# A change to a kernel

A Trainium2 kernel in raw Bass. Each change is traced through the code before it is run; then its result is given, and at the end why.

## The inputs

The reference program's inputs, by name, type and shape:

~~~text
x: float32 [32, 112, 256]
ctx_512: float32 [32, 375, 128]
g_xattn: float32 [1]
g_ffn: float32 [1]
L0_xattn_Wq: float32 [256, 1024]
L0_xattn_Wk: float32 [128, 1024]
L0_xattn_Wv: float32 [128, 1024]
L0_xattn_Wo: float32 [1024, 256]
L0_xattn_bo: float32 [256]
L0_ffn_router_w: float32 [256, 14]
L0_ffn_rms_w: float32 [14, 256]
L0_ffn_w1: float32 [14, 256, 512]
L0_ffn_w2: float32 [14, 512, 256]
L0_ffn_rms_w_s: float32 [2, 256]
L0_ffn_w1_s: float32 [2, 256, 512]
L0_ffn_w2_s: float32 [2, 512, 256]
~~~

## The kernel

This version passes the check below. Parts that the changes do not touch are left out, as marked.

~~~python
from contextlib import ExitStack
import numpy as np
import concourse.bass as bass
from concourse import mybir
ALU = mybir.AluOpType
ACT = mybir.ActivationFunctionType
F32 = mybir.dt.float32
F32R = mybir.dt.float32r
I32 = mybir.dt.int32
U32 = mybir.dt.uint32
AX = mybir.AxisListType.X
P = 128
B, N, D = 32, 112, 256
M, C = 375, 128
MC, MP = 3, 125
MW = M + 1
H, HD = 16, 64
PAIRS = B // 2
HW_ROW = D + 1
E, HID, TOPK, SHARED = 14, 512, 2, 2
TOK = B * N
# ... lines 22 to 29 left out
    eng.nop(nofuse=True)
def fuse_weights(nc, io, sb, banks, ctx):
    if True:
        def sem(name):
            return ctx.enter_context(nc.semaphore(name))
# ... lines 35 to 39 left out
        ident_ok, zeroed = sem("ident_ok"), sem("ident_zeroed")
        turned, turned_dve, turned_act = sem("weights_turned"), sem("turned_dve"), sem("turned_act")
# ... lines 42 to 49 stand in the diff
            sp.dma_start(wq[:], io["Wq"].rearrange("(k p) n -> p k n", p=P)).then_inc(w_in[1], 16)
            sp.dma_start(wv[:], io["Wv"]).then_inc(w_in[2], 16)
# ... lines 52 to 54 left out
            sp.dma_start(sb["bo"][:], io["bo"].partition_broadcast(N)).then_inc(bias_in, 16)
        def gpsimd(pool):
            nc.gpsimd.memset(sb["ident"][:], 0.0).then_inc(zeroed, 1)
# ... lines 58 to 68 stand in the diff
            pool.wait_ge(pad_ok, 4)
        def gpsimd_bias(pool):
            pool.wait_ge(bias_in, 16)
            pool.wait_ge(tanh_ok, 1)
            nc.gpsimd.tensor_scalar(sb["bo"][:], sb["bo"][:], sb["tanh_g"][0:N, 0:1], None, ALU.mult).then_inc(bias_ok, 1)
            pool.wait_ge(bias_ok, 1)
# ... lines 75 to 88 left out
                    last = nc.tensor.transpose(banks[i][:, j * P:(j + 1) * P], src, sb["ident"][:])
# ... lines 90 to 112 left out
        def scalar(act):
# ... lines 114 to 120 left out
            for i in range(16):
                act.wait_ge(fused, i + 1)
                scale = HD ** -0.5 if i < 8 else sb["tanh_g"][:, 0:1]
# ... lines 124 to 129 left out
        def vector(dve):
            dve.wait_ge(tanh_ok, 1)
            for i in range(16):
                dve.wait_ge(fused_hi, i + 1)
                scale = HD ** -0.5 if i < 8 else sb["tanh_g"][:, 0:1]
# ... lines 135 to 140 left out
    for at, parts in ((0, 2), (2 * HID, 4)):
# ... lines 142 to 144 left out
def attend(nc, io, sb, banks):
    with ExitStack() as ctx:
        def buf(name, shape, dt=F32):
            return ctx.enter_context(nc.sbuf_tensor(name, shape, dt))
        def sem(name):
            return ctx.enter_context(nc.semaphore(name))
# ... lines 151 to 163 left out
        for name, shape in (("wk", [P, H * HD]), ("wq", [P, 2, H * HD]), ("wv", [P, H * HD]), ("wo", [P, 8, D]),
                            ("wkT", [P, 8, P]), ("wqT", [P, 8, 2, P]), ("wvT", [P, 8, P])):
# ... lines 166 to 179 left out
        we_in = buf("we_in", [P, WSIZE])
        we = buf("we_split", [P, 2 * WSIZE], F32R)
# ... lines 182 to 188 stand in the diff
        h_stored = [sem(f"h_stored{b}") for b in range(2)]
        res_ready, kv_hi_ready, kv_lo_ready = sem("res_ready"), sem("kv_hi_ready"), sem("kv_lo_ready")
# ... lines 191 to 205 left out
        ident = sb["ident"]
# ... lines 207 to 234 left out
        block = ctx.enter_context(nc.Block())
# ... lines 236 to 241 left out
        def _(sp):
# ... lines 243 to 274 left out
            def store(bi, b):
                sp.wait_ge(h_ready, 2 * bi + 2)
                apart(sp)
                sp.dma_start(io["x2_rows"][bass.ds(bi * N, N)], x2[:, b, :]).then_inc(x_stored[b], 16)
                sp.dma_start(io["h_rows"][bass.ds(bi * N, N)], hrow[:, b, :]).then_inc(h_stored[b], 16)
# ... lines 280 to 282 left out
            for k in range(2):
                sp.dma_start(rms_all[:, :, k], io["rms_w"][:, k * P:(k + 1) * P].rearrange("e p -> p e"),
                             allow_slow_non_contiguous=True).then_inc(rms_landed, 16)
# ... lines 286 to 295 stand in the diff
                if not last:
# ... lines 297 to 307 left out
                if not first and not last:
# ... lines 309 to 325 stand in the diff
        @block.gpsimd
# ... lines 327 to 583 left out
        def _(dve):
# ... lines 585 to 610 left out
            def turned(p, s):
                dve.wait_ge(pT_hi, steps(p, s) + 1)
                at = (s // 4) % 2, slice(None), slice((s % 4) * N, (s % 4 + 1) * N)
# ... lines 614 to 699 left out
            ln2_stats(last, 1)
# ... lines 701 to 717 stand in the diff
def by_group(rows, g):
    return rows[4 * P * g:4 * P * (g + 1)].rearrange("(p t) d -> p t d", t=4)
def shared_hidden(nc, sb, g, e, j, bank):
    for n, (k, (w, h)) in enumerate((k, q) for k in range(2) for q in PRODUCTS):
        last = nc.tensor.matmul(bank[:, :], sb["w1s_" + w][:, e, k, j * P:(j + 1) * P], hT_of(sb, h, g)[:, k, :],
                                start=n == 0, stop=n == 5)
# ... lines 724 to 726 left out
        last = nc.tensor.matmul(bank[:, (t % 2) * D:(t % 2 + 1) * D], hid[h][:, e, j, t * P:(t + 1) * P],
                                sb["w2s_" + w][:, e, j, :], start=n == 0, stop=n == 11)
    return last
def front(nc, io, sb, banks, ctx):
    if True:
        def buf(name, shape, dt=F32):
            return ctx.enter_context(nc.sbuf_tensor("front_" + name, shape, dt))
        def sem(name):
            sb["sem_" + name] = ctx.enter_context(nc.semaphore("front_" + name))
            return sb["sem_" + name]
        h_in = [sb[f"h_in{g}"] for g in range(GROUPS)]
        w1_in, w2_in = sb["w1_in"], sb["w2_in"]
# ... lines 739 to 742 left out
        both, pos, scan = tie, prob, [logit, scan1]
        code_i = buf("code_i", [P, E], I32)
        code = buf("code", [P, E])
        rowmax = buf("rowmax", [P, TILES])
        rowsum = buf("rowsum", [P, TILES])
# ... lines 748 to 767 stand in the diff
        rw_landed, rw_hi, rw_lo = sem("rw_landed"), sem("rw_hi"), sem("rw_lo")
# ... lines 769 to 782 stand in the diff
        def sync(sp):
            def load_h(g):
                sp.dma_start(h_in[g][:], by_group(io["h_rows"], g)).then_inc(h_landed[g], 16)
            def load_weights(e):
                sp.dma_start(rms_s[:, e, :], io["rms_w_s"][e].rearrange("(k p) -> p k", p=P),
# ... lines 788 to 797 stand in the diff
            load_weights(0)
            for g in range(4, GROUPS):
# ... lines 800 to 817 stand in the diff
        def gpsimd(pool):
            nc.gpsimd.iota(code_i[:], pattern=[[-1, E]], base=E, channel_multiplier=0).then_inc(code_made, 1)
            nc.gpsimd.memset(ones[:], 1.0).then_inc(consts, 1)
            nc.gpsimd.memset(above[:], 1.0).then_inc(consts, 1)
            pool.wait_ge(consts, 2)
            nc.gpsimd.affine_select(out=above[:], in_=above[:], compare_op=ALU.is_ge, fill=0.0, base=-1,
                                    pattern=[[1, P]], channel_multiplier=-1).then_inc(consts, 1)
            nc.gpsimd.memset(smaller[:], 1.0).then_inc(consts, 1)
            pool.wait_ge(consts, 4)
# ... lines 827 to 847 stand in the diff
                if g >= 2:
# ... lines 849 to 888 left out
            def output(i):
                e = items[i][1]
                pe.wait_ge(hid_lo_ok, 4 * i + 4)
                for t in range(4):
                    if i > 0 and t % 2 == 0:
                        pe.wait_ge(acc_done, 4 * (i - 1) + t + 2)
# ... lines 895 to 897 left out
            def count_tokens():
                pe.wait_ge(consts, 3)
                pe.wait_ge(step, 1)
# ... lines 901 to 912 stand in the diff
            pe.wait_ge(acc_done, 4 * len(items))
        def weight_parts():
            for e in range(2):
                for k in range(2):
                    yield e, {q: sb["w1s_" + q][:, e, k, :] for q in ("hi", "lo")}, w1_in[:, e, k, :], rms_s[:, e, k:k + 1]
# ... lines 918 to 940 left out
        def vector(dve):
# ... lines 942 to 984 left out
            def gate_pick(k):
# ... lines 986 to 989 left out
                nc.vector.tensor_tensor(pick[k][:], codes, wide(first_code), ALU.is_equal).then_inc(gate, 1)
                if k == 0:
                    dve.wait_ge(gate, n + 2)
                    nc.vector.scalar_tensor_tensor(out=prob[:], in0=pick[0][:], scalar=-2.0, in1=prob[:], op0=ALU.mult,
                                                   op1=ALU.add).then_inc(gate, 1)
            def gate_weights():
                nc.vector.scalar_tensor_tensor(out=rowsum[:], in0=top[0][:], scalar=TOP_EPS, in1=top[1][:], op0=ALU.add,
                                               op1=ALU.add).then_inc(gate, 1)
# ... lines 998 to 1007 stand in the diff
                dve.wait_ge(consts, 6)
                nc.vector.tensor_copy(tile_f[:], tile_i[:]).then_inc(step, 1)
                nc.vector.memset(scan[0][:, 0:1, :], 0.0).then_inc(step, 1)
            def plan_count():
                dve.wait_ge(counted, 2)
                total = COUNT_BANK[1][:, 0:TILES * E].rearrange("p (t e) -> p t e", e=E)
                nc.vector.tensor_copy(scan[0][:, 1:TILES, :], total[:, 0:TILES - 1, :]).then_inc(step, 1)
# ... lines 1015 to 1046 left out
            def plan_slots():
                n = 24
                dve.wait_ge(step, n)
                for k in range(TOPK):
# ... lines 1051 to 1059 stand in the diff
                                        offset[0:1, :].unsqueeze(1).to_broadcast([1, SLOT_TILES, E]), ALU.is_ge
                                        ).then_inc(step, 1)
                nc.vector.tensor_scalar(free_f[:], offset[0:1, :], 1.0, None, ALU.add).then_inc(step, 1)
                dve.wait_ge(step, 29)
                nc.vector.tensor_reduce(owner[:], begun[:], AX, ALU.add).then_inc(step, 1)
# ... lines 1065 to 1096 left out
            def accumulate(i, t):
                g, e = items[i]
                if e == 0 and t == 0 and g in (0, 2):
                    dve.wait_ge(acc_landed[g > 1], 16 * (5 if g else 2))
                dve.wait_ge(o_done, 2 * i + t // 2 + 1)
                if e:
                    dve.wait_ge(acc_done, 4 * i + t - 3)
                out = O_BANK[t // 2][:, (t % 2) * D:(t % 2 + 1) * D]
                nc.vector.tensor_tensor(acc[:, 4 * g + t, :], out, acc[:, 4 * g + t, :], ALU.add).then_inc(acc_done, 1)
# ... lines 1106 to 1143 left out
            for t in range(4):
                accumulate(2, t)
            plan_owner()
            for i in range(4, len(items)):
                for j in range(4):
# ... lines 1149 to 1154 stand in the diff
        return {"sync": sync, "gpsimd": gpsimd, "tensor": tensor, "scalar": scalar, "vector": vector}
def load_experts(sp, io, sb, experts):
    for e in experts:
        sp.dma_start(sb["weights"][:, e % RING, :].bitcast(F32), io["w_split"][e]).then_inc(sb["w_landed"][e % RING], 16)
def routed_experts(nc, io, sb, banks, ctx):
    if True:
        def sem(name):
# ... lines 1162 to 1188 stand in the diff
            for e in range(RING):
                sp.wait_ge(sb["w_landed"][e % RING], 16 * (e // RING) + 16)
                sp.nop(nofuse=True).then_inc(w_ready, 1)
            for e in range(RING, E):
                gone = sp.value_load(free_at[0:1, e - RING + 1:e - RING + 2], min_val=1, max_val=SLOT_TILES + 1)
                sp.wait_ge(o_done, gone)
                apart(sp)
                load_experts(sp, io, sb, [e])
# ... lines 1197 to 1214 stand in the diff
            for k in range(2):
                last = nc.tensor.transpose(HT_BANK[b][:, k * P:(k + 1) * P], h_in[:, t % HB, k * P:(k + 1) * P],
                                           sb["ident"][:])
            last.then_inc(h_turned, 1)
        def tensor(pe):
# ... lines 1220 to 1233 left out
                    last = nc.tensor.transpose(T_BANK[b][:, j * P:(j + 1) * P], hs[:, b, j * P:(j + 1) * P], sb["ident"][:])
                last.then_inc(hid_turned, 1)
            def output(t, slot):
# ... lines 1237 to 1240 left out
                for j in range(4):
                    at = 4 * HID + 2 * j * D
                    nc.tensor.matmul(O_BANK[b][:, :], hidT["hi"][:, b, j, :], part(slot, at, 2 * D), start=j == 0,
                                     stop=j == 3, skip_group_check=True)
                for j in range(4):
                    at = 4 * HID + 2 * j * D
# ... lines 1247 to 1250 left out
            slots = {}
# ... lines 1252 to 1261 left out
        def scalar(act):
# ... lines 1263 to 1268 left out
            def silu(t):
# ... lines 1270 to 1273 left out
                nc.scalar.activation(hs[:, b, :], H_BANK[b][:, :], ACT.Silu).then_inc(silu_ready, 1)
            def hidden_hi(t):
# ... lines 1276 to 1278 left out
                    act.wait_ge(o_done, t)
                nc.scalar.copy(hidT["hi"][:, b, :, :], T_BANK[b][:, :].rearrange("p (j n) -> p j n", j=4)).then_inc(hidT_hi, 1)
# ... lines 1281 to 1290 stand in the diff
                    silu(t)
                if t + 1 < SLOT_TILES:
                    rows_hi(t + 1)
                if 1 <= t <= SLOT_TILES:
# ... lines 1295 to 1304 stand in the diff
            dve.wait_ge(w_ready, e + 1)
# ... lines 1306 to 1308 left out
        def vector(dve):
            def hidden_lo(t):
                b = t % 2
                dve.wait_ge(hidT_hi, t + 1)
                nc.vector.tensor_tensor(hidT["lo"][:, b, :, :], T_BANK[b][:, :].rearrange("p (j n) -> p j n", j=4),
# ... lines 1314 to 1322 stand in the diff
                if 1 <= t <= SLOT_TILES:
# ... lines 1324 to 1329 left out
def shared_after(nc, io, sb, banks, ctx):
    if True:
        def sem(name):
            return ctx.enter_context(nc.semaphore("after_" + name))
        hs, hid = sb["silu"], {q: sb["hid_" + q] for q in ("hi", "lo")}
        acc, y_all = sb["acc"], sb["y_all"]
        y_landed = [sem(f"y_landed{g}") for g in range(GROUPS)]
        y_added, out_stored = sem("y_added"), sem("out_stored")
        h_done, silu_done, hid_hi_ok, hid_lo_ok = sem("h_done"), sem("silu_done"), sem("hid_hi"), sem("hid_lo")
        o_done, acc_done = sem("o_done"), sem("acc_done")
# ... lines 1340 to 1345 stand in the diff
            for b, sent in enumerate(sb["y_sent"]):
                sp.wait_ge(sent, 16 * len(range(b, SLOT_TILES, len(sb["y_sent"]))))
            for g in order:
                for k in range(TOPK):
# ... lines 1350 to 1369 stand in the diff
                pe.wait_ge(hid_lo_ok, 4 * i + 4)
                if i >= 2:
                    pe.wait_ge(acc_done, 4 * (i - 2) + 4)
                for t in range(4):
                    last = shared_output(nc, sb, hid, e, t, O_BANK[2 * e + t // 2])
# ... lines 1375 to 1384 left out
        def scalar(act):
            for i, (g, e) in enumerate(items):
                for j in range(4):
# ... lines 1388 to 1390 left out
                    nc.scalar.activation(hs[:, j % 2, :], H_BANK[j][:, :], ACT.Silu).then_inc(silu_done, 1)
# ... lines 1392 to 1394 left out
                    nc.scalar.copy(hid["hi"][:, e, j, :], hs[:, j % 2, :]).then_inc(hid_hi_ok, 1)
# ... lines 1396 to 1409 stand in the diff
                for j in range(4):
# ... lines 1411 to 1418 stand in the diff
    with ExitStack() as ctx:
        sb["w_landed"] = [ctx.enter_context(nc.semaphore(f"place{i}_landed")) for i in range(RING)]
        def over(place, size, buffers):
            at = 0
            for name, shape, dt in buffers:
                sb[name] = nc.alloc_sbuf_tensor_at("over_" + name, shape, dt, offset=place + 4 * at)
                at += -(-int(np.prod(shape[1:])) // 8) * 8
            assert at <= size, (at, size)
# ... lines 1427 to 1446 stand in the diff
        second = routed_experts(nc, io, sb, banks, ctx)
        third = shared_after(nc, io, sb, banks, ctx)
        block = ctx.enter_context(nc.Block())
        @block.sync
# ... lines 1451 to 1465 left out
        @block.vector
        def _(dve):
# ... lines 1468 to 1474 stand in the diff
def build(nc, io):
    scratch(nc, io)
    with ExitStack() as ctx:
        def keep(name, shape, dt=F32):
            return ctx.enter_context(nc.sbuf_tensor("keep_" + name, shape, dt))
        sb = {n: keep(n, s, dt) for n, s, dt in KEPT}
        banks = [ctx.enter_context(nc.psum_tensor(f"bank{i}", [P, 512], F32)) for i in range(8)]
        with ExitStack() as ctx2:
# ... lines 1483 to 1485 left out
            attend(nc, io, sb, banks)
        for n, s, dt in MIX_BUFS:
# ... lines 1488 to 1504 stand in the diff
            ("w2s_hi", [P, SHARED, 4, D], F32R), ("w2s_lo", [P, SHARED, 4, D], F32R)]
# ... lines 1506 to 1513 left out
    arrays, io = {}, {}
# ... lines 1515 to 1517 left out
        io[short] = nc.dram_tensor("in_" + short, a.shape, mybir.dt.from_np(a.dtype), kind="ExternalInput").ap()
# ... lines 1519 to 1522 left out
~~~

## The check

Each version is built for the chip and then run in the instruction-level simulator with its race detector on. The run must end, and the outputs must be finite and agree with the reference within bounds. A version can fail by a data race, a semaphore race, a deadlock, NaN or inf, wrong values, a read of memory that it has not written, or a refusal by the build. The simulator fills memory that was never written with NaN and refuses most reads of bytes that still belong to an earlier tile. The race detector takes semaphore waits and drains, with what follows from them, as order. Queue order serves between TensorE's matmuls and transposes, except in the row-tile case below; on another engine it does not order a compute instruction's write after an earlier compute instruction's read, whatever the distance. It also counts as data races, when nothing orders them, two engines on one PSUM bank and 32-partition quadrant, reads included; two matmuls from different row tiles of one tiling mode into one bank and quadrant; and two Pool instructions in which different Q7 cores both read or both write the same 16 partitions, the cores being counted from each operand's start partition. A wait on an engine's compute instruction covers its earlier compute instructions. Most reads of SBUF or PSUM bytes last written under another tensor's name are refused, padding included.

## Change 1, to the kernel above

~~~diff
--- before.py
+++ after.py
@@ -42,8 +42,7 @@
         fused, fused_hi, fused_lo = sem("fused"), sem("fused_hi"), sem("fused_lo")
         sb["fused_lo"] = fused_lo
         tanh_ok, pad_ok = sem("tanh_ok"), sem("pad_ok")
-        bias_in, bias_ok, fill_ok = sem("bias_in"), sem("bias_ok"), sem("fill_ok")
-        sb["zeroed"], sb["fill_ok"] = zeroed, fill_ok
+        bias_in, bias_ok = sem("bias_in"), sem("bias_ok")
         groups = [(4 * i + par, 4 * i + par + 2) for i in range(4) for par in (0, 1)]
         def sync(sp):
             sp.dma_start(wk[:], io["Wk"]).then_inc(w_in[0], 16)
@@ -58,11 +57,6 @@
             pool.wait_ge(zeroed, 1)
             nc.gpsimd.affine_select(out=sb["ident"][:], in_=sb["ident"][:], compare_op=ALU.not_equal, fill=1.0,
                                     base=0, pattern=[[-1, P]], channel_multiplier=1).then_inc(ident_ok, 1)
-            nc.gpsimd.memset(sb["fill"][:], 0.0).then_inc(zeroed, 1)
-            nc.gpsimd.iota(sb["spare"][:], pattern=[[P, SLOT_TILES]], base=TOPK * TOK, channel_multiplier=1
-                           ).then_inc(fill_ok, 1)
-            pool.wait_ge(zeroed, 2)
-            pool.wait_ge(fill_ok, 1)
             for part in ("kvT_hi", "kvT_lo"):
                 for b in range(2):
                     nc.gpsimd.memset(sb[part][:, b, M:MW].bitcast(F32), 0.0).then_inc(pad_ok, 1)
@@ -182,7 +176,7 @@
         rms_e = buf("rms_e", [P, 2])
         rms_all = buf("rms_all", [P, E, 2])
         hrow = buf("hrow", [N, 2, HW_ROW])
-        x_landed, slots_filled = sem("x_landed"), sem("slots_filled")
+        x_landed = sem("x_landed")
         res_landed = [sem(f"res_landed{b}") for b in range(2)]
         kv_landed = [sem(f"kv_landed{b}") for b in range(2)]
         x_stored = [sem(f"x_stored{b}") for b in range(2)]
@@ -286,10 +280,6 @@
             load_kv(0, 1)
             load_res(0, 0)
             load_res(0, 1)
-            sp.wait_ge(sb["zeroed"], 2)
-            sp.wait_ge(sb["fill_ok"], 1)
-            empty = sb["fill"][:].unsqueeze(1).to_broadcast([P, SLOT_TILES, ROW])
-            sp.dma_start(io["sorted"].rearrange("(t p) d -> p t d", p=P), empty).then_inc(slots_filled, 16)
             load_x(1)
             def body(p, jobs):
                 first, last = isinstance(p, int) and p == 0, XT not in jobs
@@ -309,17 +299,12 @@
                     store_expert(p - 1)
                 store(2 * p, 0)
             body(0, FULL)
-            sp.wait_ge(slots_filled, 16)
-            spare_rows = io["sorted"].rearrange("(t p) d -> p t d", p=P)[:, :, D:D + 1]
-            sp.dma_start(spare_rows, sb["spare"][:].bitcast(F32).unsqueeze(2), allow_slow_non_contiguous=True
-                         ).then_inc(slots_filled, 16)
             with sp.Fori(1, PAIRS - 2) as p:
                 body(p, FULL)
             body(PAIRS - 2, FULL)
             body(PAIRS - 1, LAST)
             store(B - 1, 1)
             sp.wait_ge(we_stored, 16 * E)
-            sp.wait_ge(slots_filled, 32)
             for b in range(2):
                 sp.wait_ge(x_stored[b], 16 * PAIRS)
                 sp.wait_ge(h_stored[b], 16 * PAIRS)
@@ -701,17 +686,20 @@
             ln2_aggregate(last, 1)
             ln2_apply(last, 1)
 SHARED_BUFS = [("ident", [P, P], F32), ("tanh_g", [P, 2], F32), ("bo", [N, D], F32),
-               ("spare", [P, (TOK * TOPK + E * (P - 1)) // P], I32), ("kvT_hi", [P, 2, MW], F32R), ("kvT_lo", [P, 2, MW], F32R),
+               ("kvT_hi", [P, 2, MW], F32R), ("kvT_lo", [P, 2, MW], F32R),
                ("wqk_hi", [P, H, 2 * C], F32R), ("wqk_lo", [P, H, 2 * C], F32R),
                ("wvo_hi", [P, H, D], F32R), ("wvo_lo", [P, H, D], F32R)]
 TILES = TOK // P
 GROUPS = TILES // 4
 SLOT_TILES = (TOK * TOPK + E * (P - 1)) // P
-ROW = D + 2
 WSIZE = 2 * HID + 4 * D
 RING = 5
 BEFORE = 5
 COUNT_AFTER = 1
+COLS = TOPK * TILES
+CHUNK = 8
+CHUNKS = COLS // CHUNK
+CHUNKS_IN = {4: (0, 1), 5: (2, 3), 6: (4, 5), 7: (6,)}
 PRODUCTS = [("hi", "hi"), ("lo", "hi"), ("hi", "lo")]
 def hT_of(sb, q, g):
     return sb[f"hT_{q}{g}"]
@@ -748,20 +736,24 @@
         top = [buf(f"top{k}", [P, TILES]) for k in range(TOPK)]
         first_code = buf("first_code", [P, TILES])
         pick = [sb[f"pick{k}"] for k in range(TOPK)]
-        meta = buf("meta", [P, TILES, TOPK, 2])
+        weight_of = sb["weight_of"]
         ones, above, smaller, weighed = sb["ones"], sb["above"], sb["smaller"], sb["weighed"]
         count = buf("count", [P, E])
         count_i = buf("count_i", [P, E], I32)
         tiles = buf("tiles", [P, E])
         offset = buf("offset", [P, E])
-        slot_f = buf("slot_f", [P, TILES, TOPK])
-        slot = buf("slot", [P, TILES, TOPK], U32)
+        slot_f, slot_i = sb["slot_f"], sb["slot_i"]
+        tile_no, lane_no = sb["tile_no"], sb["lane_no"]
+        count_up_i, count_up = sb["count_up_i"], sb["count_up"]
+        place_i, place = [sb["place_i0"], sb["place_i1"]], [sb["place0"], sb["place1"]]
+        pad_i, pad_row = sb["pad_i"], sb["pad_row"]
+        block_f, from_f, to_f = sb["block_f"], sb["from_f"], sb["to_f"]
+        lane_hot, tile_hot, placed = sb["lane_hot"], sb["tile_hot"], sb["placed"]
         tile_i = sb["tile_i"]
         tile_f, begun, owner, round_ = sb["tile_f"], sb["begun"], sb["owner"], [sb["round0"], sb["round1"]]
         free_f = buf("free_f", [1, E])
         hs, hid = sb["silu"], {q: sb["hid_" + q] for q in ("hi", "lo")}
-        acc, rows = sb["acc"], sb["rows"]
-        RB = 4
+        acc = sb["acc"]
         h_landed = [sem(f"h_landed{g}") for g in range(GROUPS)]
         w_landed, rms_landed = [sem(f"ws_landed{e}") for e in range(SHARED)], sem("rms_landed")
         w_hi, w_lo = sem("ws_hi"), sem("ws_lo")
@@ -769,14 +761,14 @@
         turned, hT_hi, hT_lo = sem("turned"), sem("hT_hi"), sem("hT_lo")
         lt_done, lt_copied, l_turned, l_ready = sem("lt_done"), sem("lt_copied"), sem("l_turned"), sem("l_ready")
         code_made, gate, exp_done = sem("code_made"), sem("gate"), sem("exp_done")
-        consts, step, counted, meta_ok, slot_ok = sem("consts"), sem("step"), sem("counted"), sem("meta_ok"), sem("slot_ok")
+        consts, step, counted, weight_ok = sem("consts"), sem("step"), sem("counted"), sem("weight_ok")
+        nums_i, nums_ok = sem("nums_i"), sem("nums_ok")
+        lanes, tile_eq, hot_ok, hot_used = sem("lanes"), sem("tile_eq"), sem("hot_ok"), sem("hot_used")
+        decoded, rows_of_ok = sem("decoded"), sem("rows_of_ok")
         acc_landed = [sem(f"acc_landed{i}") for i in range(2)]
-        rows_landed = [sem(f"rows_landed{b}") for b in range(RB)]
-        rows_sent = [sem(f"rows_sent{b}") for b in range(RB)]
-        meta_set = sem("meta_set")
         h_done, silu_done, hid_hi_ok, hid_lo_ok = sem("h_done"), sem("silu_done"), sem("hid_hi"), sem("hid_lo")
         o_done, acc_done = sem("o_done"), sem("acc_done")
-        H_BANK, O_BANK, COUNT_BANK = banks[0:4], banks[4:6], banks[6:8]
+        H_BANK, O_BANK, COUNT_BANK, PLACE_BANK = banks[0:4], banks[4:6], banks[6:8], banks[7]
         TURN_BANK, LT_BANK, L_BANK = banks[0:4], banks[4:6], banks[6:8]
         items = [(g, e) for g in range(BEFORE) for e in range(SHARED)]
         GATE_END, PLAN_END = 19, 39
@@ -788,10 +780,6 @@
                              allow_slow_non_contiguous=True).then_inc(rms_landed, 16)
                 sp.dma_start(w1_in[:, e], io["w1_s"][e].rearrange("(k p) n -> p k n", p=P)).then_inc(w_landed[e], 16)
                 sp.dma_start(w2_in[:, e], io["w2_s"][e].rearrange("(j p) n -> p j n", p=P)).then_inc(w_landed[e], 16)
-            def load_rows(u):
-                two = by_group(io["h_rows"], u // 2)[:, 2 * (u % 2):2 * (u % 2) + 2, 0:D]
-                for k in range(TOPK):
-                    sp.dma_start(rows[:, u % RB, :, k, 0:D], two).then_inc(rows_landed[u % RB], 16)
             sp.dma_start(rw[:], io["router_w"].rearrange("(k p) e -> p k e", p=P)).then_inc(rw_landed, 16)
             for g in range(4):
                 load_h(g)
@@ -800,18 +788,12 @@
                 load_h(g)
             load_weights(1)
             sp.wait_ge(l_ready, GROUPS)
-            for g in range(BEFORE):
+            for g in range(GROUPS):
                 sp.dma_start(acc[:, 4 * g:4 * g + 4, :], by_group(io["x2_rows"], g)).then_inc(acc_landed[g > 1], 16)
-            sp.wait_ge(w_lo, 6)
-            for u in range(RB):
-                load_rows(u)
-            for g in range(BEFORE, GROUPS):
-                sp.dma_start(acc[:, 4 * g:4 * g + 4, :], by_group(io["x2_rows"], g)).then_inc(acc_landed[1], 16)
             sp.wait_ge(step, PLAN_END)
+            sp.wait_ge(nums_ok, 4)
+            sp.wait_ge(lanes, 4)
             load_experts(sp, io, sb, [0])
-            for u in range(RB, 2 * GROUPS):
-                sp.wait_ge(rows_sent[u % RB], 64 * (u // RB))
-                load_rows(u)
             for e in (1, 2):
                 sp.wait_ge(h_done, 16 * e)
                 load_experts(sp, io, sb, [e])
@@ -827,21 +809,16 @@
             nc.gpsimd.affine_select(out=smaller[:], in_=smaller[:], compare_op=ALU.is_ge, fill=0.0, base=-1,
                                     pattern=[[1, E], [-1, E]], channel_multiplier=0).then_inc(consts, 1)
             nc.gpsimd.iota(tile_i[:], pattern=[[1, SLOT_TILES]], base=0, channel_multiplier=0).then_inc(consts, 1)
-            for k in range(TOPK):
-                nc.gpsimd.iota(meta[:, :, k, 0].bitcast(I32), pattern=[[4 * P, GROUPS], [1, 4]], base=k * TOK,
-                               channel_multiplier=4).then_inc(meta_ok, 1)
-            pool.wait_ge(meta_ok, 2 + TOPK)
-            pool.wait_ge(slot_ok, 1)
-            for u in range(2 * GROUPS):
-                b = u % RB
-                pool.wait_ge(rows_landed[b], 32 * (u // RB) + 32)
-                nc.gpsimd.tensor_copy(rows[:, b, :, :, D:ROW], meta[:, 2 * u:2 * u + 2, :, :]).then_inc(meta_set, 1)
-                pool.wait_ge(meta_set, u + 1)
-                for t in range(2):
-                    for k in range(TOPK):
-                        at = slot[:, 2 * u + t, k:k + 1]
-                        nc.gpsimd.indirect_dma_start(io["sorted"], bass.IndirectOffsetOnAxis(ap=at, axis=0),
-                                                     rows[:, b, t, k, :], None).then_inc(rows_sent[b], 16)
+            nc.gpsimd.iota(count_up_i[:], pattern=[[1, P]], base=0, channel_multiplier=0).then_inc(nums_i, 1)
+            nc.gpsimd.iota(place_i[0][:].rearrange("p (g t) -> p g t", t=4), pattern=[[0, TOPK * GROUPS], [1, 4]], base=0,
+                           channel_multiplier=4).then_inc(nums_i, 1)
+            nc.gpsimd.iota(place_i[1][:].rearrange("p (g t) -> p g t", t=4), pattern=[[1, TOPK * GROUPS], [0, 4]], base=1,
+                           channel_multiplier=0).then_inc(nums_i, 1)
+            nc.gpsimd.iota(pad_i[:], pattern=[[P, SLOT_TILES]], base=TOPK * TOK, channel_multiplier=1).then_inc(nums_i, 1)
+            pool.wait_ge(nums_i, 4)
+            for made, whole in ((count_up, count_up_i), (place[0], place_i[0]), (place[1], place_i[1]), (pad_row, pad_i)):
+                nc.gpsimd.tensor_copy(made[:], whole[:]).then_inc(nums_ok, 1)
+            pool.wait_ge(nums_ok, 4)
         def tensor(pe):
             def turn(g):
                 pe.wait_ge(h_landed[g], 16)
@@ -901,12 +878,22 @@
                 for lhs, bank in ((above, COUNT_BANK[0]), (ones, COUNT_BANK[1])):
                     nc.tensor.matmul(bank[:, 0:TILES * E], lhs[:], both[:].rearrange("p t e -> p (t e)"), start=True,
                                      stop=True).then_inc(counted, 1)
+            def place_rows(c):
+                pe.wait_ge(hot_ok, 3 * c + 3)
+                for m in range(CHUNK):
+                    last = nc.tensor.matmul(PLACE_BANK[:, 0:2 * SLOT_TILES], lane_hot[:, c % 2, m, :],
+                                            tile_hot[:, c % 2, m, :, :].rearrange("p n t -> p (n t)"),
+                                            start=c == 0 and m == 0, stop=c == CHUNKS - 1 and m == CHUNK - 1,
+                                            skip_group_check=True)
+                last.then_inc(hot_used, 1)
             for i in range(len(items)):
                 hidden(i)
                 if i > 0:
                     output(i - 1)
                 if i == COUNT_AFTER:
                     count_tokens()
+                for c in CHUNKS_IN.get(i - 1, ()):
+                    place_rows(c)
             pe.wait_ge(silu_done, 4 * len(items))
             sb["turn_first_rows"](pe)
             output(len(items) - 1)
@@ -998,10 +985,9 @@
                 dve.wait_ge(gate, 18)
                 nc.vector.reciprocal(rowsum[:], rowsum[:]).then_inc(gate, 1)
                 dve.wait_ge(gate, GATE_END)
-                dve.wait_ge(meta_ok, 2)
                 for k in range(TOPK):
-                    nc.vector.scalar_tensor_tensor(out=meta[:, :, k, 1], in0=top[k][:], scalar=sb["tanh_g"][:, 1:2],
-                                                   in1=rowsum[:], op0=ALU.mult, op1=ALU.mult).then_inc(meta_ok, 1)
+                    nc.vector.scalar_tensor_tensor(out=weight_of[:, k, :], in0=top[k][:], scalar=sb["tanh_g"][:, 1:2],
+                                                   in1=rowsum[:], op0=ALU.mult, op1=ALU.mult).then_inc(weight_ok, 1)
             def plan_both():
                 dve.wait_ge(gate, 17)
                 nc.vector.tensor_tensor(both[:], pick[0][:], pick[1][:], ALU.add).then_inc(step, 1)
@@ -1051,9 +1037,55 @@
                     nc.vector.tensor_tensor(scan[k][:], pos[:], pick[k][:], ALU.mult).then_inc(step, 1)
                 for k in range(TOPK):
                     dve.wait_ge(step, n + 1 + k)
-                    nc.vector.tensor_reduce(slot_f[:, :, k], scan[k][:], AX, ALU.add).then_inc(step, 1)
+                    nc.vector.tensor_reduce(slot_f[:, k, :], scan[k][:], AX, ALU.add).then_inc(step, 1)
                 dve.wait_ge(step, n + 4)
-                nc.vector.tensor_copy(slot[:], slot_f[:]).then_inc(slot_ok, 1)
+                slots = slot_f[:].rearrange("p k t -> p (k t)")
+                nc.vector.tensor_copy(slot_i[:], slots).then_inc(lanes, 1)
+                dve.wait_ge(lanes, 1)
+                nc.vector.tensor_scalar(slot_i[:], slot_i[:], 7, None, ALU.arith_shift_right).then_inc(lanes, 1)
+                dve.wait_ge(lanes, 2)
+                nc.vector.tensor_copy(tile_no[:], slot_i[:]).then_inc(lanes, 1)
+                dve.wait_ge(lanes, 3)
+                nc.vector.scalar_tensor_tensor(out=lane_no[:], in0=tile_no[:], scalar=-float(P), in1=slots, op0=ALU.mult,
+                                               op1=ALU.add).then_inc(lanes, 1)
+            def make_hot(c):
+                b, cols = c % 2, slice(CHUNK * c, CHUNK * c + CHUNK)
+                def each(t, n):
+                    return t[:, cols].unsqueeze(2).to_broadcast([P, CHUNK, n])
+                def up_to(n):
+                    return count_up[:, 0:n].unsqueeze(1).to_broadcast([P, CHUNK, n])
+                if c == 0:
+                    dve.wait_ge(nums_ok, 4)
+                    dve.wait_ge(lanes, 4)
+                if c >= 2:
+                    dve.wait_ge(hot_used, c - 1)
+                if c >= 1:
+                    dve.wait_ge(hot_ok, 3 * c)
+                nc.vector.tensor_tensor(placed[:], up_to(SLOT_TILES), each(tile_no, SLOT_TILES), ALU.is_equal).then_inc(tile_eq, 1)
+                nc.vector.tensor_tensor(lane_hot[:, b, :, :], up_to(P), each(lane_no, P), ALU.is_equal).then_inc(hot_ok, 1)
+                dve.wait_ge(tile_eq, c + 1)
+                for n in range(2):
+                    nc.vector.tensor_tensor(tile_hot[:, b, :, n, :], placed[:], each(place[n], SLOT_TILES), ALU.mult
+                                            ).then_inc(hot_ok, 1)
+            def decode():
+                dve.wait_ge(hot_used, CHUNKS)
+                within, block = PLACE_BANK[:, 0:SLOT_TILES], PLACE_BANK[:, SLOT_TILES:2 * SLOT_TILES]
+                nc.vector.tensor_copy(block_f[:], block).then_inc(decoded, 1)
+                dve.wait_ge(decoded, 1)
+                nc.vector.scalar_tensor_tensor(out=to_f[:], in0=block_f[:], scalar=float(4 * P), in1=within, op0=ALU.mult,
+                                               op1=ALU.add).then_inc(decoded, 1)
+                nc.vector.tensor_scalar(from_f[:], block_f[:], GROUPS + 1.0, -float(TOK), ALU.is_ge, ALU.mult).then_inc(decoded, 1)
+                nc.vector.scalar_tensor_tensor(out=pad_row[:], in0=block_f[:], scalar=0.0, in1=pad_row[:], op0=ALU.is_equal,
+                                               op1=ALU.mult).then_inc(decoded, 1)
+                dve.wait_ge(decoded, 2)
+                nc.vector.tensor_scalar(to_f[:], to_f[:], -float(4 * P), 0.0, ALU.add, ALU.max).then_inc(decoded, 1)
+                dve.wait_ge(decoded, 5)
+                nc.vector.tensor_tensor(from_f[:], from_f[:], to_f[:], ALU.add).then_inc(decoded, 1)
+                nc.vector.tensor_tensor(to_f[:], to_f[:], pad_row[:], ALU.add).then_inc(decoded, 1)
+                dve.wait_ge(decoded, 6)
+                nc.vector.tensor_copy(sb["from_row"][:], from_f[:]).then_inc(rows_of_ok, 1)
+                dve.wait_ge(decoded, 7)
+                nc.vector.tensor_copy(sb["to_row"][:], to_f[:]).then_inc(rows_of_ok, 1)
             def plan_begun():
                 dve.wait_ge(step, 28)
                 nc.vector.tensor_tensor(begun[:], tile_f[:].unsqueeze(2).to_broadcast([1, SLOT_TILES, E]),
@@ -1149,6 +1181,10 @@
                     split_hidden(i, j)
                 for t in range(4):
                     accumulate(i - 1, t)
+                for c in CHUNKS_IN.get(i, ()):
+                    make_hot(c)
+                if i - 1 == max(CHUNKS_IN):
+                    decode()
             sb["split_first_rows"](dve)
             for t in range(4):
                 accumulate(len(items) - 1, t)
@@ -1162,27 +1198,21 @@
             return ctx.enter_context(nc.semaphore("routed_" + name))
         HB, YB = 6, 4
         weights, expert_of, ring_of, free_at = sb["weights"], sb["expert_of"], sb["ring_of"], sb["free_at"]
-        h_in, meta, y = sb["tile_in"], sb["tile_meta"], sb["y"]
+        h_in, y = sb["tile_in"], sb["y"]
         hT = {q: sb["tile_hT_" + q] for q in ("hi", "lo")}
         hidT = {q: sb["hidT_" + q] for q in ("hi", "lo")}
         hs = sb["silu"]
         h_landed = [sem(f"h_landed{b}") for b in range(HB)]
         y_sent = sb["y_sent"] = [sem(f"y_sent{b}") for b in range(YB)]
-        w_ready, meta_ok = sem("w_ready"), sem("meta_ok")
+        w_ready = sem("w_ready")
         h_turned, hT_hi, hT_lo = sem("h_turned"), sem("hT_hi"), sem("hT_lo")
         hid_done, silu_ready, hid_turned = sem("hid_done"), sem("silu_ready"), sem("hid_turned")
         hidT_hi, hidT_lo = sem("hidT_hi"), sem("hidT_lo")
         o_done, y_half, y_ready = sem("o_done"), sem("y_half"), sem("y_ready")
         HT_BANK, H_BANK, T_BANK, O_BANK = banks[0:2], banks[2:4], banks[4:6], banks[6:8]
-        rows = io["sorted"].rearrange("(t p) d -> p t d", p=P)
-        def load_rows(eng, t):
-            eng.dma_start(h_in[:, t % HB, :], rows[:, t, :]).then_inc(h_landed[t % HB], 16)
         def sync(sp):
-            for b in range(4):
-                sp.wait_ge(sb[f"sem_rows_sent{b}"], 64 * len(range(b, 2 * GROUPS, 4)))
-            for t in range(HB):
-                load_rows(sp, t)
             sp.wait_ge(sb["sem_h_done"], 8 * BEFORE)
+            sp.wait_ge(sb["sem_rows_of_ok"], 2)
             load_experts(sp, io, sb, [3])
             sp.wait_ge(sb["sem_o_done"], 4 * BEFORE)
             load_experts(sp, io, sb, [4])
@@ -1197,18 +1227,22 @@
                 sp.wait_ge(sb["w_landed"][e % RING], 16 * (e // RING) + 16)
                 sp.nop(nofuse=True).then_inc(w_ready, 1)
         def gpsimd(pool):
-            def take_meta(t):
-                pool.wait_ge(h_landed[t % HB], 16 * (t // HB) + 16)
-                nc.gpsimd.tensor_copy(meta[:, t, :], h_in[:, t % HB, D:ROW]).then_inc(meta_ok, 1)
-            for t in range(2):
-                take_meta(t)
+            def fetch(t):
+                if t >= HB:
+                    pool.wait_ge(h_turned, t - HB + 1)
+                at = sb["from_row"][:, t:t + 1]
+                nc.gpsimd.indirect_dma_start(h_in[:, t % HB, :], None, io["h_rows"], bass.IndirectOffsetOnAxis(ap=at, axis=0)
+                                             ).then_inc(h_landed[t % HB], 16)
+            pool.wait_ge(sb["sem_rows_of_ok"], 2)
+            for t in range(HB):
+                fetch(t)
             for t in range(SLOT_TILES):
-                if t + 2 < SLOT_TILES:
-                    take_meta(t + 2)
                 pool.wait_ge(y_ready, t + 1)
-                at = meta[:, t, 0:1].bitcast(U32)
+                at = sb["to_row"][:, t:t + 1]
                 nc.gpsimd.indirect_dma_start(io["y_rows"], bass.IndirectOffsetOnAxis(ap=at, axis=0), y[:, t % YB, :], None
                                              ).then_inc(y_sent[t % YB], 16)
+                if t + HB < SLOT_TILES:
+                    fetch(t + HB)
         def turn_rows(pe, t):
             b = t % 2
             pe.wait_ge(h_landed[t % HB], 16 * (t // HB) + 16)
@@ -1281,10 +1315,9 @@
             def first_half(t):
                 b = t % 2
                 act.wait_ge(o_done, t + 2)
-                act.wait_ge(meta_ok, t + 1)
                 if t >= YB:
                     act.wait_ge(y_sent[(t - YB) % YB], 16 * ((t - YB) // YB) + 16)
-                nc.scalar.activation(y[:, t % YB, :], O_BANK[b][:, 0:D], ACT.Copy, scale=meta[:, t, 1:2]).then_inc(y_half, 1)
+                nc.scalar.copy(y[:, t % YB, :], O_BANK[b][:, 0:D]).then_inc(y_half, 1)
             rows_hi(0)
             for t in range(SLOT_TILES + 2):
                 if t < SLOT_TILES:
@@ -1295,10 +1328,6 @@
                     hidden_hi(t - 1)
                 if t >= 2:
                     first_half(t - 2)
-                if 0 <= t - 1 and t - 1 + HB < SLOT_TILES:
-                    act.wait_ge(h_turned, t)
-                    act.wait_ge(meta_ok, t)
-                    load_rows(act, t - 1 + HB)
         def rows_lo(dve, t):
             b = t % 2
             e = dve.value_load(expert_of[0:1, t:t + 1], min_val=0, max_val=E - 1)
@@ -1314,9 +1343,8 @@
                                         hidT["hi"][:, b, :, :].bitcast(F32), ALU.subtract).then_inc(hidT_lo, 1)
             def second_half(t):
                 dve.wait_ge(y_half, t + 1)
-                nc.vector.scalar_tensor_tensor(out=y[:, t % YB, :], in0=O_BANK[t % 2][:, D:2 * D],
-                                               scalar=meta[:, t, 1:2], in1=y[:, t % YB, :], op0=ALU.mult,
-                                               op1=ALU.add).then_inc(y_ready, 1)
+                nc.vector.tensor_tensor(y[:, t % YB, :], O_BANK[t % 2][:, D:2 * D], y[:, t % YB, :], ALU.add
+                                        ).then_inc(y_ready, 1)
             for t in range(SLOT_TILES + 2):
                 if t + 1 < SLOT_TILES:
                     rows_lo(dve, t + 1)
@@ -1340,6 +1368,7 @@
         H_BANK, O_BANK = banks[0:4], banks[4:8]
         items = [(g, e) for g in range(BEFORE, GROUPS) for e in range(SHARED)]
         order = list(range(BEFORE, GROUPS)) + list(range(BEFORE))
+        Y_IN = {1: order[0:3], 2: order[3:5], 3: order[5:7]}
         def sync(sp):
             def store(g):
                 sp.dma_start(by_group(io["out"], g), acc[:, 4 * g:4 * g + 4, :]).then_inc(out_stored, 16)
@@ -1350,20 +1379,14 @@
                     sp.dma_start(y_all[:, k, 4 * g:4 * g + 4, :], by_group(io["y_rows"][k * TOK:(k + 1) * TOK], g)
                                  ).then_inc(y_landed[g], 16)
             for g in range(BEFORE):
-                sp.wait_ge(y_added, TOPK * (order.index(g) + 1))
+                sp.wait_ge(y_added, 4 * TOPK * (order.index(g) + 1))
                 store(g)
             for g in range(BEFORE, GROUPS):
                 sp.wait_ge(acc_done, 8 * (g - BEFORE) + 8)
                 store(g)
             sp.wait_ge(out_stored, 16 * GROUPS)
         def gpsimd(pool):
-            for n, g in enumerate(order):
-                pool.wait_ge(y_landed[g], 32)
-                whole = acc[:, 4 * g:4 * g + 4, :]
-                for k in range(TOPK):
-                    if k:
-                        pool.wait_ge(y_added, TOPK * n + k)
-                    nc.gpsimd.tensor_tensor(whole, whole, y_all[:, k, 4 * g:4 * g + 4, :], ALU.add).then_inc(y_added, 1)
+            pool.wait_ge(y_added, 4 * TOPK * GROUPS)
         def tensor(pe):
             def output(i):
                 e = items[i][1]
@@ -1396,14 +1419,23 @@
         def vector(dve):
             def accumulate(i):
                 g, e = items[i]
-                if e == 0:
-                    dve.wait_ge(y_added, TOPK * (g - BEFORE + 1))
                 for t in range(4):
                     dve.wait_ge(o_done, 2 * i + t // 2 + 1)
                     if e:
                         dve.wait_ge(acc_done, 4 * i + t - 3)
+                    else:
+                        dve.wait_ge(y_added, 4 * TOPK * order.index(g) + 4 + t + 1)
                     out = O_BANK[2 * e + t // 2][:, (t % 2) * D:(t % 2 + 1) * D]
                     nc.vector.tensor_tensor(acc[:, 4 * g + t, :], out, acc[:, 4 * g + t, :], ALU.add).then_inc(acc_done, 1)
+            def add_routed(g):
+                dve.wait_ge(y_landed[g], 32)
+                for k in range(TOPK):
+                    for t in range(4 * g, 4 * g + 4):
+                        if k:
+                            dve.wait_ge(y_added, 4 * TOPK * order.index(g) + t - 4 * g + 1)
+                        nc.vector.scalar_tensor_tensor(out=acc[:, t, :], in0=y_all[:, k, t, :],
+                                                       scalar=sb["weight_of"][:, k, t:t + 1], in1=acc[:, t, :],
+                                                       op0=ALU.mult, op1=ALU.add).then_inc(y_added, 1)
             for i, (g, e) in enumerate(items):
                 if i >= 2:
                     accumulate(i - 2)
@@ -1411,8 +1443,11 @@
                     dve.wait_ge(hid_hi_ok, 4 * i + j + 1)
                     nc.vector.tensor_tensor(hid["lo"][:, e, j, :], hs[:, j % 2, :],
                                             hid["hi"][:, e, j, :].bitcast(F32), ALU.subtract).then_inc(hid_lo_ok, 1)
-            for i in (len(items) - 2, len(items) - 1):
-                accumulate(i)
+                if i + 1 == len(items):
+                    accumulate(i - 1)
+                for n in Y_IN.get(i, ()):
+                    add_routed(n)
+            accumulate(len(items) - 1)
             dve.wait_ge(acc_done, 4 * len(items))
         return {"sync": sync, "gpsimd": gpsimd, "tensor": tensor, "scalar": scalar, "vector": vector}
 def mix(nc, io, sb, banks):
@@ -1427,20 +1462,28 @@
         ring, slot = sb["weights_at"], 2 * WSIZE
         over(ring, slot, [("logitT", [E, 2, 4 * P], F32), ("logit", [P, TILES, E], F32), ("gate_prob", [P, TILES, E], F32),
                           ("tie", [P, TILES, E], F32), ("scan1", [P, TILES, E], F32), ("ones", [P, P], F32),
-                          ("above", [P, P], F32), ("smaller", [P, E, E], F32), ("weighed", [P, E, E], F32)])
+                          ("above", [P, P], F32), ("smaller", [P, E, E], F32), ("weighed", [P, E, E], F32),
+                          ("count_up_i", [P, P], I32), ("place_i0", [P, COLS], I32), ("place_i1", [P, COLS], I32),
+                          ("pad_i", [P, SLOT_TILES], I32), ("slot_f", [P, TOPK, TILES], F32), ("slot_i", [P, COLS], I32)])
         for i in range(2):
             over(ring + 4 * (i + 1) * slot, slot,
                  [(f"hT_{q}{g}", [P, 2, 4 * P], F32R) for g in (2 * i, 2 * i + 1) for q in ("hi", "lo")])
         over(ring + 12 * slot, slot,
              [("hT_hi4", [P, 2, 4 * P], F32R), ("hT_lo4", [P, 2, 4 * P], F32R),
               ("begun", [1, SLOT_TILES, E], F32), ("tile_i", [1, SLOT_TILES], I32), ("tile_f", [1, SLOT_TILES], F32),
-              ("owner", [1, SLOT_TILES], F32), ("round0", [1, SLOT_TILES], F32), ("round1", [1, SLOT_TILES], F32)])
+              ("owner", [1, SLOT_TILES], F32), ("round0", [1, SLOT_TILES], F32), ("round1", [1, SLOT_TILES], F32),
+              ("tile_no", [P, COLS], F32),
+              ("lane_no", [P, COLS], F32), ("place0", [P, COLS], F32), ("place1", [P, COLS], F32), ("count_up", [P, P], F32),
+              ("pad_row", [P, SLOT_TILES], F32), ("block_f", [P, SLOT_TILES], F32), ("from_f", [P, SLOT_TILES], F32),
+              ("to_f", [P, SLOT_TILES], F32)])
         over(ring + 16 * slot, slot, [("hid_hi", [P, 2, 4, 4 * P], F32R)])
         over(ring + 16 * slot, slot, [("h_in6", [P, 4, HW_ROW], F32)])
         over(ring, 4 * slot, [("y_all", [P, TOPK, TILES, D], F32)])
         over(sb["acc_at"], TILES * D, [(f"h_in{g}", [P, 4, HW_ROW], F32) for g in range(6)])
-        over(sb["rows_at"], 8 * TOPK * ROW, [("w1_in", [P, SHARED, 2, HID], F32), ("w2_in", [P, SHARED, 4, D], F32)])
-        over(sb["rows_at"], 8 * TOPK * ROW,
+        over(sb["stage_at"], STAGE, [("w1_in", [P, SHARED, 2, HID], F32), ("w2_in", [P, SHARED, 4, D], F32)])
+        over(sb["stage_at"], STAGE, [("lane_hot", [P, 2, CHUNK, P], F32R), ("tile_hot", [P, 2, CHUNK, 2, SLOT_TILES], F32R),
+                                     ("placed", [P, CHUNK, SLOT_TILES], F32)])
+        over(sb["stage_at"], STAGE,
              [("tile_hT_hi", [P, 2, 2, P], F32R), ("tile_hT_lo", [P, 2, 2, P], F32R), ("hidT_hi", [P, 2, 4, P], F32R),
               ("hidT_lo", [P, 2, 4, P], F32R), ("y", [P, 4, D], F32)])
         first = front(nc, io, sb, banks, ctx)
@@ -1468,7 +1511,7 @@
             for part in (first, second, third):
                 part["vector"](dve)
 def scratch(nc, io):
-    for name, shape in (("x2_rows", (TOK, D)), ("h_rows", (TOK, HW_ROW)), ("sorted", (SLOT_TILES * P, ROW)),
+    for name, shape in (("x2_rows", (TOK, D)), ("h_rows", (TOK, HW_ROW)),
                         ("w_split", (E, P, 2 * WSIZE)), ("y_rows", (TOPK * TOK + SLOT_TILES * P, D))):
         if name not in io:
             io[name] = nc.dram_tensor(name, shape, F32).ap()
@@ -1488,17 +1531,19 @@
             sb[n] = keep(n, s, dt)
             if n == "acc":
                 sb["acc_at"] = nc.sbuf_base - 4 * TILES * D
-            if n == "rows":
-                sb["rows_at"] = nc.sbuf_base - 4 * 8 * TOPK * ROW
+            if n == "stage":
+                sb["stage_at"] = nc.sbuf_base - 4 * STAGE
             if n == "weights":
                 sb["weights_at"] = nc.sbuf_base - 4 * RING * 2 * WSIZE
         mix(nc, io, sb, banks)
-KEPT = [("ident", [P, P], F32), ("tanh_g", [P, 2], F32), ("fill", [P, ROW], F32)]
+KEPT = [("ident", [P, P], F32), ("tanh_g", [P, 2], F32)]
+STAGE = 4816
 MIX_BUFS = [("weights", [P, RING, 2 * WSIZE], F32R), ("acc", [P, TILES, D], F32), ("pick0", [P, TILES, E], F32),
             ("pick1", [P, TILES, E], F32), ("expert_of", [1, SLOT_TILES], I32), ("ring_of", [1, SLOT_TILES], I32),
             ("free_at", [1, E], I32),
-            ("rows", [P, 4, 2, TOPK, ROW], F32), ("silu", [P, 2, HID], F32), ("hid_lo", [P, 2, 4, 4 * P], F32R),
-            ("tile_in", [P, 6, ROW], F32), ("tile_meta", [P, SLOT_TILES, 2], F32),
+            ("from_row", [P, SLOT_TILES], U32), ("to_row", [P, SLOT_TILES], U32), ("weight_of", [P, TOPK, TILES], F32),
+            ("stage", [P, STAGE], F32), ("silu", [P, 2, HID], F32), ("hid_lo", [P, 2, 4, 4 * P], F32R),
+            ("tile_in", [P, 6, HW_ROW], F32),
             ("hT_hi5", [P, 2, 4 * P], F32R), ("hT_lo5", [P, 2, 4 * P], F32R),
             ("hT_hi6", [P, 2, 4 * P], F32R), ("hT_lo6", [P, 2, 4 * P], F32R),
             ("w1s_hi", [P, SHARED, 2, HID], F32R), ("w1s_lo", [P, SHARED, 2, HID], F32R),
~~~

### Trace

1. Hunks in order.
 - fuse_weights: `fill`, `spare`, `fill_ok` and their Pool writes go; `zeroed` now reaches 1.
 - attend: the fill DMAs and `slots_filled` go.
 - Constants: COLS=56, CHUNK=8, CHUNKS=7, CHUNKS_IN; ROW goes.
 - front: `meta` becomes `weight_of`; new slot, place and hot buffers, new semaphores, PLACE_BANK=banks[7].
 - front sync: row loads go; `acc` loads merge; waits on `nums_ok` and `lanes` precede expert 0.
 - front Pool: iotas and copies replace the scatter.
 - front PE: `place_rows`. front DVE: lane arithmetic, `make_hot`, `decode`.
 - routed: Pool gathers with `from_row`, scatters with `to_row`; weights leave ACT and DVE.
 - shared_after: the routed add moves from Pool to DVE and is now weighted there, with new `y_added` counts.
 - Overlays, STAGE, KEPT and MIX_BUFS change to match.

2. Removed semaphores. `sb["zeroed"]`, `fill_ok` and `slots_filled` lose their waits in the same hunks as their increments: the three SP waits and Pool's two waits go. Pool's remaining `pool.wait_ge(zeroed, 1)` is met by the ident memset. No printed wait is orphaned.

3. Overlay spaces. TILES=28, GROUPS=7, SLOT_TILES=8946//128=69, slot=4096 words.
 - Slot 0: 1024+4*392+128+128+200+200+128+56+56+72+56+56 = 3672.
 - Slot 3: 2048+968+5*72+56*4+128+4*72 = 4016.
 - Stage: lane_hot 2048, tile_hot 2208, placed 552 make 4808 of 4816; the other two sets make 4096 each.
 All the asserts in `over` hold.

4. Do the values decode to the right rows? `place[0]` is 4p+t and `place[1]` is 1 plus the group, 1 to 14. For k=1 and group 0, block is 8: `to_f` = 8*512+within-512 = 3584+within, and `from_f` adds -3584 because block is at least GROUPS+1=8. An empty slot has block 0: `to_f` is clamped to 0 and takes `pad_row` = 7168+128t+p, which lies inside `y_rows`. Lanes are slot minus 128*(slot>>7). The largest place value, 4*127+3=511, is small, and each slot receives at most one contribution. The numbers agree with `by_group`.

5. PE and DVE order over the chunks. DVE runs `make_hot` 0 and 1 at i=4, 2 and 3 at i=5, 4 and 5 at i=6, 6 at i=7; PE runs `place_rows` one item later. At DVE i=5, `make_hot(2)` waits `hot_used` 1, which PE gives at its i=5 after `output(4)`. That needs `hid_lo_ok` 20 and accumulations of item 3, both issued earlier by DVE. `make_hot(6)` waits `hot_used` 5, met by `place_rows(4)` at PE i=7. `decode` at i=8 waits 7, met by `place_rows(6)` at PE i=8. No cycle appears.

6. Buffers inside `make_hot`. `placed` is rewritten only after `dve.wait_ge(hot_ok, 3 * c)`, which covers both previous readers. `lane_hot` and `tile_hot` half b is rewritten after `dve.wait_ge(hot_used, c - 1)`, that is after chunk c-2's matmuls. `placed` is read after `tile_eq` reaches c+1. At c=0 the stage still holds weight inputs; PE's hidden products and the DVE waits on their results come between, though the exact split lines are left out.

7. Bank 7. `place_rows(0)` has start=True and waits `hot_ok` 3, which covers DVE's earlier reads of COUNT_BANK[1]. DVE reads it in `decode` after `hot_used` 7. Routed `O_BANK[1]` is bank 7 again, but its first write depends on `h_landed`, hence on Pool's `pool.wait_ge(sb["sem_rows_of_ok"], 2)`. Each decode instruction takes at most one PSUM tensor: the first copy takes `block`, the next takes `within`. Both are legal by the Trainium skill's PSUM page.

8. `decode`, by count of `decoded`: block_f 1; `to_f` combined 2; `from_f` flag 3; `pad_row` masked 4. After a wait for 2, `to_f` is clamped in place and gives 5. Reading `block_f` after the wait for 1 is covered. After `dve.wait_ge(decoded, 5)` two instructions follow with nothing between:
 `nc.vector.tensor_tensor(from_f[:], from_f[:], to_f[:], ALU.add).then_inc(decoded, 1)`
 `nc.vector.tensor_tensor(to_f[:], to_f[:], pad_row[:], ALU.add).then_inc(decoded, 1)`
 The first reads `to_f`; the second overwrites it. Is the write held behind the read? The wait for 5 precedes the reader and says nothing about its completion. The next wait, `dve.wait_ge(decoded, 6)`, comes after the writer. The check states that on an engine other than TensorE queue order does not order a write after an earlier read, whatever the distance. No other engine's semaphore stands between them. This is an unordered write after read on all 69 words of `to_f`, on 128 partitions.

9. Is any other piece of the rewrite guarding it? Both operands live in slot 3 under the one name `to_f`, so the bytes are identical. The VectorE page's DRAIN is a pipeline flush after an op, not an explicit drain in the code, and that page says it is no data-visibility fence. The finding stands. By contrast, the lane arithmetic waits `lanes` 1, 2 and 3 between its steps and reuses `slot_i` only after the first of them.

10. Expert loads over the new buffers. Expert 0 lands on slot 0 after `lanes` 4 and `nums_ok` 4, which cover the readers of `slot_f`, `slot_i` and the integer sources. Expert 3 lands on slot 3 after `sem_rows_of_ok` 2. Its two increments are the last copies from `from_f` and `to_f`. Covered.

11. Routed Pool. `fetch(t)` for t>=6 waits `h_turned` t-5, so PE has finished reading that slot; `h_landed` counts 16 for each use of a slot. At t=6 the fetch follows the scatter of tile 0, whose `y_ready` 1 needs no later fetch. `from_row` and `to_row` are written under their own names before the wait for 2.

12. `acc` loads: `acc_landed[1]` collects groups 2 to 6, 80, against the wait for 16*5. `y_added` totals 56; group 5 (index 0) needs 5+t before its shared add, and `add_routed` runs at i=1 before `accumulate(0)` at i=2. `store` for group 0 waits 24, as three groups give. `weight_ok` is never awaited, but DVE waits on other engines many times between `weight_of`'s write and its use, for instance `y_landed`, which follows `rows_of_ok`. That orders it.

13. Forecast. Arithmetic, spaces, chunk pipeline and counts hold up. The fault met is in `decode`: the add into `to_f` is issued right behind the add that reads `to_f`, both after the wait for `decoded` 5, with no wait between. It is present on every schedule, since the instruction order is fixed, and the race detector is expected to report it as a data race in SBUF.

Verdict before the run: it fails with a data race (chance of passing: 6 in 100).

### Result

The version passed the check. It also gave the right result on a Trainium2 chip.

## Why change 1 passed

A near version deadlocked:

~~~text
DeadlockException: Deadlock detected!
simulate(): machine quiescent with 7 timeline(s) still parked — deadlock:
  Core 0: DVE waits for an instruction of its own.
  The program has branches, so an instruction said to be still to come may never run.
  Core 0: DVE is stuck at I-15649 (TensorTensor, kernel.py:1427): after_y_added (Sem239) is 32 and must be >= 45. DVE I-15679 (TensorScalarPtr, kernel.py:1436) would add 1, but comes 15 instructions after this wait, on the same engine; 23 more instructions would add to it.
[cut]
~~~

From that version to this one:

~~~diff
--- before.py
+++ after.py
@@ -1368,5 +1368,6 @@
         H_BANK, O_BANK = banks[0:4], banks[4:8]
         items = [(g, e) for g in range(BEFORE, GROUPS) for e in range(SHARED)]
-        Y_IN = {1: (0, 1), 2: (2, 3), 3: (4, 5, 6)}
+        order = list(range(BEFORE, GROUPS)) + list(range(BEFORE))
+        Y_IN = {1: order[0:3], 2: order[3:5], 3: order[5:7]}
         def sync(sp):
             def store(g):
@@ -1374,10 +1375,10 @@
             for b, sent in enumerate(sb["y_sent"]):
                 sp.wait_ge(sent, 16 * len(range(b, SLOT_TILES, len(sb["y_sent"]))))
-            for g in range(GROUPS):
+            for g in order:
                 for k in range(TOPK):
                     sp.dma_start(y_all[:, k, 4 * g:4 * g + 4, :], by_group(io["y_rows"][k * TOK:(k + 1) * TOK], g)
                                  ).then_inc(y_landed[g], 16)
             for g in range(BEFORE):
-                sp.wait_ge(y_added, 4 * TOPK * (g + 1))
+                sp.wait_ge(y_added, 4 * TOPK * (order.index(g) + 1))
                 store(g)
             for g in range(BEFORE, GROUPS):
@@ -1423,15 +1424,14 @@
                     if e:
                         dve.wait_ge(acc_done, 4 * i + t - 3)
-                        dve.wait_ge(y_added, 4 * TOPK * g + 4 + t + 1)
+                    else:
+                        dve.wait_ge(y_added, 4 * TOPK * order.index(g) + 4 + t + 1)
                     out = O_BANK[2 * e + t // 2][:, (t % 2) * D:(t % 2 + 1) * D]
                     nc.vector.tensor_tensor(acc[:, 4 * g + t, :], out, acc[:, 4 * g + t, :], ALU.add).then_inc(acc_done, 1)
             def add_routed(g):
                 dve.wait_ge(y_landed[g], 32)
-                if g >= BEFORE:
-                    dve.wait_ge(acc_done, 8 * (g - BEFORE) + 4)
                 for k in range(TOPK):
                     for t in range(4 * g, 4 * g + 4):
                         if k:
-                            dve.wait_ge(y_added, 4 * TOPK * g + t - 4 * g + 1)
+                            dve.wait_ge(y_added, 4 * TOPK * order.index(g) + t - 4 * g + 1)
                         nc.vector.scalar_tensor_tensor(out=acc[:, t, :], in0=y_all[:, k, t, :],
                                                        scalar=sb["weight_of"][:, k, t:t + 1], in1=acc[:, t, :],
~~~

The place that broke in the near version is the order of shared and routed adds into `acc` for groups 5 and 6. Items 0 to 3 are (5,0), (5,1), (6,0), (6,1).

In the near version `accumulate(1)` runs at the top of DVE's trip i=3 and waits `4 * TOPK * g + 4 + t + 1` = 45. `Y_IN` has by then added groups 0 to 3, so `y_added` is 4·8 = 32. Group 5 is added later in that same trip. This is the message exactly: 32 against 45, with 1 + 23 = 24 increments (groups 4, 5, 6) behind the wait on DVE itself. The rule, from the message, is that an engine cannot pass a wait which only its own later instructions satisfy.

Here `Y_IN = {1: order[0:3], ...}` adds groups 5, 6 and 0 at i=1, making 24. `accumulate(0)` at i=2 waits 5 to 8. `accumulate(2)`, at i=3, waits 13 to 16, with 40 reached. The e=1 items wait on `o_done` and `acc_done`, no longer on `y_added`, so each block sees routed adds, then e=0, then e=1.

Why the `to_f` pair in `decode` was not reported is not shown by the run.

The trace in hindsight. Step 8 went wrong as a forecast. It quoted `nc.vector.tensor_tensor(to_f[:], to_f[:], pad_row[:], ALU.add)` behind the add that reads `to_f`, and took the check's queue-order sentence to mean that the detector would report the pair. No printed wait separates them, so the stated rule and the run disagree. A possible reason, likely at most, is that the second add itself reads the same `to_f` elements before overwriting them in place; no run isolates this. The simulator's silence does not prove the pair safe on the chip; the correct chip result is one observation. The passing version does contain the pair.

Step 9 named the VectorE page's pipeline flush and rightly took it for no fence, but its "The finding stands" repeats step 8's forecast, as step 13 does.

Step 2 miscounted. Four SP waits go, not three: one on `zeroed`, one on `fill_ok` and two on `slots_filled`. Those on `zeroed` and `fill_ok` stand in another hunk than the increments. Its conclusion that no printed wait is orphaned holds.

Step 12 counted group 5's shared add and the store of group 0 correctly, and took the shared adds no further. Group 6's wait of 13 to 16, and `accumulate(1)`, where the near version stuck, were not run by hand.

To carry over. When an add is moved onto the engine that also waits for it, list that engine's instructions in order and check that each wait's count is reached by increments issued before it, for every group and item.
